# A change to a kernel

A Trainium2 kernel in raw Bass. Each change is traced through the code before it is run; then its result is given, and at the end why.

## The inputs

From the reference program:

~~~python
kernel_name = 'mk_metaformer_d1_conv_nchw256_f18715'
_drawn_inputs = setup_inputs
def setup_inputs(seed: int = 0):
    np.random.seed(seed)
    _w = jnp.asarray
    def _rec_inputs():
        import jax
        import jax.numpy as jnp
        _gk = jax.random.key(seed)
        x = -0.000929 + 1 * jax.random.normal(jax.random.fold_in(_gk, 1), (1, 256, 64, 64), jnp.float32)
        return x
    x = _rec_inputs()
    def _L0_conv_setup():
        import jax, jax.numpy as jnp
        import numpy as np
        N_FEAT = 256
        NUM_HEADS = 8
        EPS = 1e-12
        def _l2norm(t):
            n = jnp.linalg.norm(t, axis=-1, keepdims=True)
            return t / jnp.maximum(n, EPS)
        key = jax.random.key(seed)
        k1, k2, k3 = jax.random.split(key, 3)
        b, c, h, w = (1, N_FEAT, 64, 64)
        x = jax.random.normal(k1, (b, c, h, w), dtype=jnp.float32)
        w_qkv = jax.random.normal(k2, (3 * c, c), dtype=jnp.float32) * (1.0 / np.sqrt(c))
        w_proj = jax.random.normal(k3, (c, c), dtype=jnp.float32) * (1.0 / np.sqrt(c))
        temperature = jnp.ones((NUM_HEADS, 1, 1), dtype=jnp.float32)
        return {'x': x, 'w_qkv': w_qkv, 'w_proj': w_proj, 'temperature': temperature}
    _L0_conv_all = _L0_conv_setup()
    _L0_conv_in = {k: v for k, v in _L0_conv_all.items() if k in ('w_qkv', 'w_proj', 'temperature', )}
    del _L0_conv_all
    def _L0_ffn_setup():
        import jax, jax.numpy as jnp
        import numpy as np
        N_EXPERTS = 8
        TOP_K = 2
        key = jax.random.key(seed)
        ks = jax.random.split(key, 5)
        B, T, C, E, H = (8, 2048, 256, 8, 682)
        scale = 1.0 / np.sqrt(C)
        return {'x': jax.random.normal(ks[0], (B, T, C), dtype=jnp.float32), 'router_w': jax.random.normal(ks[1], (E, C), dtype=jnp.float32) * scale, 'w1': jax.random.normal(ks[2], (E, H, C), dtype=jnp.float32) * scale, 'w2': jax.random.normal(ks[3], (E, C, H), dtype=jnp.float32) * (1.0 / np.sqrt(H)), 'w3': jax.random.normal(ks[4], (E, H, C), dtype=jnp.float32) * scale}
    _L0_ffn_all = _L0_ffn_setup()
    _L0_ffn_in = {k: v for k, v in _L0_ffn_all.items() if k in ('router_w', 'w1', 'w2', 'w3', )}
    del _L0_ffn_all
    return {
        "x": x,
        "L0_conv_w_qkv": _L0_conv_in["w_qkv"],
        "L0_conv_w_proj": _L0_conv_in["w_proj"],
        "L0_conv_temperature": _L0_conv_in["temperature"],
        "L0_ffn_router_w": _L0_ffn_in["router_w"],
        "L0_ffn_w1": _L0_ffn_in["w1"],
        "L0_ffn_w2": _L0_ffn_in["w2"],
        "L0_ffn_w3": _L0_ffn_in["w3"],
    }
def setup_inputs(seed=0):
    import zlib
    import numpy as np
    out = dict(_drawn_inputs(seed))
    spreads = {'L0_conv_temperature': (1.0, 0.2)}
    factors = {}
    for name, (base, spread) in spreads.items():
        noise = np.random.default_rng([zlib.crc32(name.encode()), seed]).standard_normal(out[name].shape)
        drawn = base * np.exp(spread * noise) if base else spread * noise
        out[name] = jnp.asarray(drawn.astype(out[name].dtype))
    for name, factor in factors.items():
        out[name] = (out[name] * factor).astype(out[name].dtype)
    return out
~~~

## The kernel

This version passes the check below. Parts that the changes do not touch are left out, as marked.

~~~python
from contextlib import ExitStack
import concourse.bass as bass
from concourse import mybir
F32, F16, I32 = mybir.dt.float32, mybir.dt.float16, mybir.dt.int32
ACT = mybir.ActivationFunctionType
ALU = mybir.AluOpType
X = mybir.AxisListType.X
P = 128
C = 256
S = 4096
NH, D = 8, 32
CK = C // P
HALF = 4
W = 512
NW = S // W
NT = S // P
TW = W // P
E, H = 8, 682
HC = (H + P - 1) // P
HL = H - (HC - 1) * P
KR = 3 * D + 2
EPS_C, EPS_T, EPS_N = 1e-6, 1e-5, 1e-12
LO, HI = range(2)
R = S // C
RW = W // C
# ... lines 26 to 28 left out
def build(nc, x, wqkv, wproj, temp, rw, w1, w2, w3, out):
    x_v = x.rearrange("a (k p) h w -> p (a k) (h w)", p=P)
    out_v = out.rearrange("a (k p) h w -> p (a k) (h w)", p=P)
    with ExitStack() as ctx:
        def sb(name, shape, dt, c=ctx):
            return c.enter_context(nc.sbuf_tensor(name, shape, dt))
        def sem(name, c=ctx):
            return c.enter_context(nc.semaphore(name))
        ident = sb("ident", [P, P], F32)
        rwt = sb("rwt", [P, CK, E], F32)
        X1 = sb("X1", [P, NT, C], F32)
        ps = ctx.enter_context(nc.psum_tensor("ps", [P, 8, W], F32))
        with ExitStack() as ab:
            K8 = sb("K8", [P, NH, S], F16, ab)
            V = sb("V", [P, NT, C], F32, ab)
            Q8 = sb("Q8", [P, 2, HALF, W], F16, ab)
            QS = X1[:].rearrange("p t c -> p (t c)").bitcast(F16).rearrange("p (n a k w) -> p n a k w", n=NW, a=2, k=CK)
            wpt = sb("wpt", [P, CK, C], F32, ab)
            ones = sb("ones", [P, P], F32, ab)
            shh = sb("shh", [P, NH, 2], F16, ab)
            phase_a(nc, ab, sb, sem, ps, x_v, wqkv, wproj, temp, rw, ident, ones, rwt, wpt, K8, V, QS, shh, Q8, X1)
            phase_b(nc, sb, sem, ps, x_v, ident, ones, wpt, K8, V, QS, Q8, X1)
        phase_c(nc, sb, sem, ps, ident, rwt, X1, w1, w2, w3, out_v)
def phase_a(nc, ab, sb, sem, ps, x_v, wqkv, wproj, temp, rw, ident, ones, rwt, wpt, K8, V, QS, shh, Q8, X1):
    with ExitStack() as c:
# ... lines 54 to 65 left out
        x_in, w_in = sem("x_in", c), sem("w_in", c)
# ... lines 67 to 72 left out
        MEAN, VAR, QA, QB, NA, NB, VA, VB = range(8)
# ... lines 74 to 207 left out
def phase_b(nc, sb, sem, ps, x_v, ident, ones, wpt, K8, V, QS, Q8, X1):
    groups = group_plan()
    NG = len(groups)
    ACC, MISC = 6, 7
    with ExitStack() as c:
        NP = 3
# ... lines 214 to 218 left out
        O = sb("O", [P, TW, CK, HALF, D], F32, c)
        xres = sb("xres", [P, CK, W], F32, c)
        q_in, x_in = [sem(f"q_in{f}", c) for f in range(2)], sem("xr_in", c)
        scored, expd, pv_done = sem("scored", c), sem("expd", c), sem("pv_done", c)
        v_sum, g_sum, den_ps, den_rec, att_copied, att_ready, att_t = [sem(n, c) for n in ("v_sum", "g_sum", "den_ps", "den_rec", "att_copied", "att_ready", "att_t")]
        zeros, zeroed = sb("zeros", [P, W], F32, c), sem("zeroed", c)
# ... lines 225 to 241 left out
        VS = [len(steps(g)) for g in range(NG)]
        GS = [len(pool_steps(g)) for g in range(NG)]
        VH, GH = sum(VS), sum(GS)
        with nc.Block() as block:
            @block.sync
            def _(sp):
                def load_q(n, f):
                        for r, a in enumerate((1, 0, 1)):
                            for j in range(HALF):
                                sp.dma_start(Q8[r * D:(r + 1) * D, f, j, :],
                                             QS[j * D:(j + 1) * D, bass.ds(n, 1), a, f, :].rearrange("p b w -> p (b w)")).then_inc(q_in[f], 16)
                def load_x(at):
                    sp.dma_start(xres[:], x_v[:, :, bass.ds(at, W)]).then_inc(x_in, 16)
                load_q(0, 0)
                load_q(0, 1)
                load_x(0)
                with sp.Fori(0, NW - 1) as n:
                    chunk, at, added = sp.snap(n + 1), sp.snap((n + 1) * W), sp.snap(2 * n + 2)
                    read = [sp.snap(2 * NG * n + (f + 1) * NG) for f in range(2)]
                    for f in range(2):
                        sp.wait_ge(scored, read[f])
                        load_q(chunk, f)
                    sp.wait_ge(proj_ps, added)
                    load_x(at)
                sp.wait_ge(x_in, 16 * NW)
            def denominators(pe, n, f):
# ... lines 268 to 403 left out
def phase_c(nc, sb, sem, ps, ident, rwt, X1, w1, w2, w3, out_v):
    w1_v = w1.rearrange("(k p) e h -> p k e h", p=P)
    w3_v = w3.rearrange("(k p) e h -> p k e h", p=P)
    with ExitStack() as c:
        gates = sb("gates", [P, NT, E], F32, c)
        mean = sb("mean", [P, NT], F32, c)
        rs = sb("rs", [P, NT], F32, c)
        W1 = sb("W1", [P, CK, E, H], F32, c)
        W3 = sb("W3", [P, CK, E, H], F32, c)
        W2 = sb("W2", [P, E, HC, C], F32, c)
        w_in, wl = sem("w_inc", c), sem("wl", c)
        xt = sb("xt", [P, CK, P], F32, c)
        xhat = sb("xhat", [P, C], F32, c)
        route(nc, sb, sem, ps, ident, rwt, X1, gates, mean, rs, xt, xhat, W1, W2, W3, w1_v, w2, w3_v, w_in)
        sg = sb("sg", [P, H], F32, c)
        hh = sb("hh", [P, H], F32, c)
        hT = sb("hT", [P, HC, P], F32, c)
        fin = sb("fin", [P, C], F32, c)
        fo = sb("fo", [P, CK, P], F32, c)
        xn, t_ps, t_cp, h1_ps, h3_ps, sg_r, h_r, ht_ps, ht_cp, y_ps, fin_r, o_ps, o_cp, o_dma, yread, ones_ = [
            sem("c_" + n, c) for n in ("xn", "t_ps", "t_cp", "h1_ps", "h3_ps", "sg_r", "h_r", "ht_ps", "ht_cp", "y_ps", "fin_r", "o_ps", "o_cp", "o_dma", "yread", "ones")]
        A1, A3, AT, AY = 0, 2, 4, 6
        halves = [(0, W), (W, H)]
        rows = [P] * (HC - 1) + [HL]
        with nc.Block() as block:
            @block.vector
            def _(v):
                v.memset(fo[:, 0, 0:1], 0.0).then_inc(o_dma, 16)
                with v.Fori(0, NT) as t:
                    v.tensor_scalar(xhat[:], X1[:, bass.ds(t, 1), :].rearrange("p a c -> p (a c)"), mean[:, bass.ds(t, 1)], rs[:, bass.ds(t, 1)], ALU.subtract, ALU.mult).then_inc(xn, 1)
                    v.wait_ge(t_ps, t + 1)
                    v.tensor_copy(xt[:], ps[:, 7, 0:C].rearrange("p (k m) -> p k m", k=CK)).then_inc(t_cp, 1)
                    for e in range(E):
                        v.wait_ge(sg_r, E * t + e + 1)
                        v.wait_ge(h3_ps, E * t + e + 1)
                        for i, (a, b) in enumerate(halves):
                            m = v.scalar_tensor_tensor(hh[:, a:b], ps[:, A3 + i, 0:b - a], gates[:, bass.ds(t, 1), e], sg[:, a:b], ALU.mult, ALU.mult)
                            m.then_inc(h_r, 1)
                        v.wait_ge(ht_ps, E * t + e + 1)
                        v.tensor_copy(hT[:, 0:4], ps[:, AT].rearrange("p (k m) -> p k m", k=4)).then_inc(ht_cp, 1)
                        v.tensor_copy(hT[:, 4], ps[:, AT + 1, 0:P]).then_inc(ht_cp, 1)
                        v.tensor_copy(hT[0:HL, 5], ps[0:HL, AT + 1, P:2 * P]).then_inc(ht_cp, 1)
                    v.wait_ge(y_ps, t + 1)
                    v.tensor_tensor(fin[:], X1[:, bass.ds(t, 1), :].rearrange("p a c -> p (a c)"), ps[:, AY, 0:C], ALU.add).then_inc(fin_r, 1)
                    v.wait_ge(o_ps, t + 1)
                    v.wait_ge(o_dma, 16 * (t + 1))
                    v.tensor_copy(fo[:], ps[:, 7, C:2 * C].rearrange("p (k m) -> p k m", k=CK)).then_inc(o_cp, 1)
            @block.scalar
            def _(s):
                with s.Fori(0, NT) as t:
                    for e in range(E):
                        s.wait_ge(h1_ps, E * t + e + 1)
                        for i, (a, b) in enumerate(halves):
                            m = s.activation(sg[:, a:b], ps[:, A1 + i, 0:b - a], ACT.Silu)
                        m.then_inc(sg_r, 1)
                        s.wait_ge(h_r, 2 * (E * t + e + 1))
            @block.sync
            def _(sp):
                with sp.Fori(0, NT) as t:
                    at, ready = sp.snap(t * P), sp.snap(t + 1)
                    sp.wait_ge(o_cp, ready)
                    sp.dma_start(out_v[:, :, bass.ds(at, P)], fo[:]).then_inc(o_dma, 16)
                sp.wait_ge(o_dma, 16 * (NT + 1))
            @block.tensor
            def _(pe):
                with pe.Fori(0, NT) as t:
                    pe.wait_ge(xn, t + 1)
                    for k in range(CK):
                        m = pe.transpose(ps[:, 7, k * P:(k + 1) * P], xhat[:, k * P:(k + 1) * P], ident[:])
                    m.then_inc(t_ps, 1)
                    pe.wait_ge(t_cp, t + 1)
                    for e in range(E):
                        for bank, wt, s_ in ((A1, W1, h1_ps), (A3, W3, h3_ps)):
                            for i, (a, b) in enumerate(halves):
                                for k in range(CK):
                                    m = pe.matmul(ps[:, bank + i, 0:b - a], xt[:, k], wt[:, k, e, a:b], start=k == 0, stop=k == CK - 1)
                            m.then_inc(s_, 1)
                        pe.wait_ge(h_r, 2 * (E * t + e + 1))
                        for k in range(HC):
                            m = pe.transpose(ps[0:rows[k], AT + k // 4, (k % 4) * P:(k % 4 + 1) * P], hh[:, k * P:k * P + rows[k]], ident[:])
                        m.then_inc(ht_ps, 1)
                        pe.wait_ge(ht_cp, 3 * (E * t + e + 1))
                        for k in range(HC):
                            m = pe.matmul(ps[:, AY, 0:C], hT[0:rows[k], k], W2[0:rows[k], e, k, :], start=e == 0 and k == 0, stop=e == E - 1 and k == HC - 1)
                    m.then_inc(y_ps, 1)
                    pe.wait_ge(fin_r, t + 1)
                    for k in range(CK):
                        m = pe.transpose(ps[:, 7, C + k * P:C + (k + 1) * P], fin[:, k * P:(k + 1) * P], ident[:])
                    m.then_inc(o_ps, 1)
                    pe.wait_ge(o_cp, t + 1)
def route(nc, sb, sem, ps, ident, rwt, X1, gates, mean, rs, xt, xhat, W1, W2, W3, w1_v, w2, w3_v, w_in):
    with ExitStack() as c:
        st = sb("st", [P, NT, 6], F32, c)
        mv = sb("mv", [P, NT, 2], F32, c)
        lg = sb("lg", [P, NT, E], F32, c)
        pr = sb("pr", [P, NT, E], F32, c)
        m1 = sb("m1", [P, NT], F32, c)
        m2 = sb("m2", [P, NT], F32, c)
        mean2 = sb("mean2", [P, NT], F32, c)
        rev = sb("rev", [P, NT, E], F32, c)
        revi = sb("revi", [P, NT, E], I32, c)
        tmp = sb("tmp", [P, NT, E], F32, c)
        oh1 = sb("oh1", [P, NT, E], F32, c)
        oh2 = sb("oh2", [P, NT, E], F32, c)
        epst = sb("epst", [P, 1], F32, c)
        stat, var_r, std_r, xn, t_ps, t_cp, l_ps, l_cp, it, ex, mx, ch, eps_r = [sem("r_" + n, c) for n in (
            "stat", "var", "std", "xn", "t_ps", "t_cp", "l_ps", "l_cp", "it", "ex", "mx", "ch", "eps")]
        aggr = sem("r_aggr", c)
        B3 = [P, NT, E]
        with nc.Block() as block:
            @block.sync
            def _(sp):
                for e in range(E):
                    for k in range(CK):
                        sp.dma_start(W1[:, k, e, :], w1_v[:, k, e, :]).then_inc(w_in, 16)
                        sp.dma_start(W3[:, k, e, :], w3_v[:, k, e, :]).then_inc(w_in, 16)
                    sp.dma_start(W2[:, e, 0:HC - 1, :], w2[e, 0:(HC - 1) * P, :].rearrange("(k p) c -> p k c", p=P)).then_inc(w_in, 16)
                    sp.dma_start(W2[0:HL, e, HC - 1, :], w2[e, (HC - 1) * P:H, :]).then_inc(w_in, 16)
                sp.wait_ge(w_in, 16 * 6 * E)
            @block.gpsimd
            def _(g):
                g.iota(revi[:], pattern=[[0, NT], [-1, E]], base=E, channel_multiplier=0).then_inc(it, 1)
                g.memset(epst[:], EPS_T).then_inc(eps_r, 1)
            @block.vector
            def _(v):
                n_ch = [0]
                def chain(ins):
                    n_ch[0] += 1
                    ins.then_inc(ch, 1)
                    v.wait_ge(ch, n_ch[0])
# ... lines 534 to 539 left out
                v.tensor_copy(mean[:], mv[:, :, 0]).then_inc(var_r, 1)
                v.wait_ge(std_r, 1)
                chain(v.reciprocal(rs[:], rs[:]))
                with v.Fori(0, NT) as t:
                    v.tensor_scalar(xhat[:], X1[:, bass.ds(t, 1), :].rearrange("p a c -> p (a c)"), mean[:, bass.ds(t, 1)], rs[:, bass.ds(t, 1)], ALU.subtract, ALU.mult).then_inc(xn, 1)
                    v.wait_ge(t_ps, t + 1)
                    v.tensor_copy(xt[:], ps[:, 7, 0:C].rearrange("p (k m) -> p k m", k=CK)).then_inc(t_cp, 1)
                    v.wait_ge(l_ps, t + 1)
                    v.tensor_copy(lg[:, bass.ds(t, 1), :], ps[:, 6:7, 0:E]).then_inc(l_cp, 1)
                v.wait_ge(l_cp, NT)
                chain(v.tensor_reduce(m1[:], lg[:], X, ALU.max))
                chain(v.tensor_tensor(lg[:], lg[:], m1[:].rearrange("p (a b) -> p a b", b=1).broadcast_to(B3), ALU.subtract))
                v.memset(tmp[:, 0, 0:1], 0.0).then_inc(mx, 1)
                v.wait_ge(mx, 1)
                v.wait_ge(ex, 1)
                chain(v.tensor_reduce(m1[:], pr[:], X, ALU.add))
                chain(v.reciprocal(m1[:], m1[:]))
                chain(v.tensor_tensor(pr[:], pr[:], m1[:].rearrange("p (a b) -> p a b", b=1).broadcast_to(B3), ALU.mult))
                v.wait_ge(it, 1)
                chain(v.tensor_copy(rev[:], revi[:]))
                def pick(best, oh, probs):
                    chain(v.tensor_reduce(best[:], probs[:], X, ALU.max))
                    b = best[:].rearrange("p (a b) -> p a b", b=1).broadcast_to(B3)
                    chain(v.tensor_tensor(oh[:], probs[:], b, ALU.is_equal))
                    chain(v.tensor_tensor(oh[:], oh[:], rev[:], ALU.mult))
                    chain(v.tensor_reduce(mean2[:], oh[:], X, ALU.max))
                    chain(v.tensor_tensor(oh[:], rev[:], mean2[:].rearrange("p (a b) -> p a b", b=1).broadcast_to(B3), ALU.is_equal))
                pick(m1, oh1, pr)
                chain(v.tensor_scalar(tmp[:], oh1[:], -1.0, 1.0, ALU.mult, ALU.add))
                chain(v.tensor_tensor(tmp[:], tmp[:], pr[:], ALU.mult))
                chain(v.tensor_tensor(tmp[:], tmp[:], oh1[:], ALU.subtract))
                pick(m2, oh2, tmp)
                chain(v.tensor_tensor(mean2[:], m1[:], m2[:], ALU.add))
                chain(v.tensor_scalar(mean2[:], mean2[:], 1e-9, None, ALU.add))
                chain(v.reciprocal(mean2[:], mean2[:]))
                chain(v.tensor_tensor(oh1[:], oh1[:], oh2[:], ALU.add))
                chain(v.tensor_tensor(gates[:], oh1[:], pr[:], ALU.mult))
                chain(v.tensor_tensor(gates[:], gates[:], mean2[:].rearrange("p (a b) -> p a b", b=1).broadcast_to(B3), ALU.mult))
            @block.scalar
            def _(s):
                s.wait_ge(eps_r, 1)
                s.wait_ge(var_r, 1)
                s.activation(rs[:], mv[:, :, 1], ACT.Sqrt, bias=epst[:]).then_inc(std_r, 1)
                s.wait_ge(mx, 1)
                s.activation(pr[:], lg[:], ACT.Exp).then_inc(ex, 1)
            @block.tensor
            def _(pe):
                with pe.Fori(0, NT) as t:
                    pe.wait_ge(xn, t + 1)
                    for k in range(CK):
                        m = pe.transpose(ps[:, 7, k * P:(k + 1) * P], xhat[:, k * P:(k + 1) * P], ident[:])
                    m.then_inc(t_ps, 1)
                    pe.wait_ge(t_cp, t + 1)
                    for k in range(CK):
                        m = pe.matmul(ps[:, 6, 0:E], xt[:, k], rwt[:, k], start=k == 0, stop=k == CK - 1)
                    m.then_inc(l_ps, 1)
                    pe.wait_ge(l_cp, t + 1)
def kernel(**inputs):
# ... lines 598 to 612 left out
    for name, a in laid.items():
        a = np.ascontiguousarray(a)
        arrays[f"in_{name}"] = a
        args.append(nc.dram_tensor(f"in_{name}", a.shape, mybir.dt.from_np(a.dtype), kind="ExternalInput").ap())
    args.append(nc.dram_tensor("result", (1, C, 64, 64), F32, kind="ExternalOutput").ap())
# ... lines 618 to 621 left out
~~~

## The check

Each version is built for the chip and then run in the instruction-level simulator with its race detector on. The run must end, and the outputs must be finite and agree with the reference within bounds. A version can fail by a data race, a semaphore race, a deadlock, NaN or inf, wrong values, a read of memory that it has not written, or a refusal by the build. The simulator fills memory that was never written with NaN and refuses most reads of bytes that still belong to an earlier tile. The race detector takes semaphore waits and drains, with what follows from them, as order. Queue order serves between TensorE's matmuls and transposes, except in the row-tile case below; on another engine it does not order a compute instruction's write after an earlier compute instruction's read, whatever the distance. It also counts as data races, when nothing orders them, two engines on one PSUM bank and 32-partition quadrant, reads included; two matmuls from different row tiles of one tiling mode into one bank and quadrant; and two Pool instructions in which different Q7 cores both read or both write the same 16 partitions, the cores being counted from each operand's start partition. A wait on an engine's compute instruction covers its earlier compute instructions. Most reads of SBUF or PSUM bytes last written under another tensor's name are refused, padding included.

## Change 1, to the kernel above

~~~diff
--- before.py
+++ after.py
@@ -19,6 +19,8 @@
 HC = (H + P - 1) // P
 HL = H - (HC - 1) * P
 KR = 3 * D + 2
+NTS = (2 * S + E * (P - 1)) // P
+NS = (NTS + 1) * P
 EPS_C, EPS_T, EPS_N = 1e-6, 1e-5, 1e-12
 LO, HI = range(2)
 R = S // C
@@ -29,6 +31,8 @@
 def build(nc, x, wqkv, wproj, temp, rw, w1, w2, w3, out):
     x_v = x.rearrange("a (k p) h w -> p (a k) (h w)", p=P)
     out_v = out.rearrange("a (k p) h w -> p (a k) (h w)", p=P)
+    sorted_x = nc.dram_tensor("sorted_x", (NS, C), F32, kind="Internal").ap()
+    sorted_y = nc.dram_tensor("sorted_y", (NTS * P, C), F32, kind="Internal").ap()
     with ExitStack() as ctx:
         def sb(name, shape, dt, c=ctx):
             return c.enter_context(nc.sbuf_tensor(name, shape, dt))
@@ -47,8 +51,8 @@
             ones = sb("ones", [P, P], F32, ab)
             shh = sb("shh", [P, NH, 2], F16, ab)
             phase_a(nc, ab, sb, sem, ps, x_v, wqkv, wproj, temp, rw, ident, ones, rwt, wpt, K8, V, QS, shh, Q8, X1)
-            phase_b(nc, sb, sem, ps, x_v, ident, ones, wpt, K8, V, QS, Q8, X1)
-        phase_c(nc, sb, sem, ps, ident, rwt, X1, w1, w2, w3, out_v)
+            phase_b(nc, sb, sem, ps, x_v, ident, ones, wpt, K8, V, QS, Q8, X1, sorted_x)
+        phase_c(nc, sb, sem, ps, ident, rwt, X1, w1, w2, w3, sorted_x, sorted_y, out_v)
 def phase_a(nc, ab, sb, sem, ps, x_v, wqkv, wproj, temp, rw, ident, ones, rwt, wpt, K8, V, QS, shh, Q8, X1):
     with ExitStack() as c:
         work = sb("work", [P, 16, W], F32, c)
@@ -205,7 +209,7 @@
                         m.then_inc(v_ps, 1)
                     pe.wait_ge(v_ready, TW * (n + 1))
                     pe.wait_ge(n_std, 4 * (n + 1))
-def phase_b(nc, sb, sem, ps, x_v, ident, ones, wpt, K8, V, QS, Q8, X1):
+def phase_b(nc, sb, sem, ps, x_v, ident, ones, wpt, K8, V, QS, Q8, X1, sorted_x):
     groups = group_plan()
     NG = len(groups)
     ACC, MISC = 6, 7
@@ -221,7 +225,7 @@
         q_in, x_in = [sem(f"q_in{f}", c) for f in range(2)], sem("xr_in", c)
         scored, expd, pv_done = sem("scored", c), sem("expd", c), sem("pv_done", c)
         v_sum, g_sum, den_ps, den_rec, att_copied, att_ready, att_t = [sem(n, c) for n in ("v_sum", "g_sum", "den_ps", "den_rec", "att_copied", "att_ready", "att_t")]
-        zeros, zeroed = sb("zeros", [P, W], F32, c), sem("zeroed", c)
+        zeros, zeroed, cleared = sb("zeros", [P, W], F32, c), sem("zeroed", c), sem("cleared", c)
         proj_ps, x1_ready = sem("proj_ps", c), sem("x1_ready", c)
         def pool_takes(t, j):
             return j == HALF - 1
@@ -255,6 +259,9 @@
                 load_q(0, 0)
                 load_q(0, 1)
                 load_x(0)
+                sp.wait_ge(zeroed, 1)
+                for i in range(NTS + 1):
+                    sp.dma_start(sorted_x[i * P:(i + 1) * P, :], zeros[:, 0:C]).then_inc(cleared, 16)
                 with sp.Fori(0, NW - 1) as n:
                     chunk, at, added = sp.snap(n + 1), sp.snap((n + 1) * W), sp.snap(2 * n + 2)
                     read = [sp.snap(2 * NG * n + (f + 1) * NG) for f in range(2)]
@@ -264,6 +271,7 @@
                     sp.wait_ge(proj_ps, added)
                     load_x(at)
                 sp.wait_ge(x_in, 16 * NW)
+                sp.wait_ge(cleared, 16 * (NTS + 1))
             def denominators(pe, n, f):
                 pe.wait_ge(v_sum, (2 * n + f + 1) * VH)
                 pe.wait_ge(g_sum, (2 * n + f + 1) * GH)
@@ -401,129 +409,73 @@
                             else:
                                 g_.wait_ge(g_sum, base + k)
                                 g_.tensor_tensor(psums[:, 0], psums[:, 0], src, ALU.add).then_inc(g_sum, 1)
-def phase_c(nc, sb, sem, ps, ident, rwt, X1, w1, w2, w3, out_v):
-    w1_v = w1.rearrange("(k p) e h -> p k e h", p=P)
-    w3_v = w3.rearrange("(k p) e h -> p k e h", p=P)
+def phase_c(nc, sb, sem, ps, ident, rwt, X1, w1, w2, w3, sorted_x, sorted_y, out_v):
     with ExitStack() as c:
-        gates = sb("gates", [P, NT, E], F32, c)
-        mean = sb("mean", [P, NT], F32, c)
-        rs = sb("rs", [P, NT], F32, c)
-        W1 = sb("W1", [P, CK, E, H], F32, c)
-        W3 = sb("W3", [P, CK, E, H], F32, c)
+        gate = sb("gate", [P, 2, NT], F32, c)
+        slot = sb("slot", [P, 2, NT], I32, c)
+        expert = sb("expert", [1, NTS], I32, c)
+        W1 = sb("W1", [P, E, CK, H], F32, c)
+        W3 = sb("W3", [P, E, CK, H], F32, c)
         W2 = sb("W2", [P, E, HC, C], F32, c)
-        w_in, wl = sem("w_inc", c), sem("wl", c)
-        xt = sb("xt", [P, CK, P], F32, c)
-        xhat = sb("xhat", [P, C], F32, c)
-        route(nc, sb, sem, ps, ident, rwt, X1, gates, mean, rs, xt, xhat, W1, W2, W3, w1_v, w2, w3_v, w_in)
-        sg = sb("sg", [P, H], F32, c)
-        hh = sb("hh", [P, H], F32, c)
-        hT = sb("hT", [P, HC, P], F32, c)
-        fin = sb("fin", [P, C], F32, c)
-        fo = sb("fo", [P, CK, P], F32, c)
-        xn, t_ps, t_cp, h1_ps, h3_ps, sg_r, h_r, ht_ps, ht_cp, y_ps, fin_r, o_ps, o_cp, o_dma, yread, ones_ = [
-            sem("c_" + n, c) for n in ("xn", "t_ps", "t_cp", "h1_ps", "h3_ps", "sg_r", "h_r", "ht_ps", "ht_cp", "y_ps", "fin_r", "o_ps", "o_cp", "o_dma", "yread", "ones")]
-        A1, A3, AT, AY = 0, 2, 4, 6
-        halves = [(0, W), (W, H)]
-        rows = [P] * (HC - 1) + [HL]
-        with nc.Block() as block:
-            @block.vector
-            def _(v):
-                v.memset(fo[:, 0, 0:1], 0.0).then_inc(o_dma, 16)
-                with v.Fori(0, NT) as t:
-                    v.tensor_scalar(xhat[:], X1[:, bass.ds(t, 1), :].rearrange("p a c -> p (a c)"), mean[:, bass.ds(t, 1)], rs[:, bass.ds(t, 1)], ALU.subtract, ALU.mult).then_inc(xn, 1)
-                    v.wait_ge(t_ps, t + 1)
-                    v.tensor_copy(xt[:], ps[:, 7, 0:C].rearrange("p (k m) -> p k m", k=CK)).then_inc(t_cp, 1)
-                    for e in range(E):
-                        v.wait_ge(sg_r, E * t + e + 1)
-                        v.wait_ge(h3_ps, E * t + e + 1)
-                        for i, (a, b) in enumerate(halves):
-                            m = v.scalar_tensor_tensor(hh[:, a:b], ps[:, A3 + i, 0:b - a], gates[:, bass.ds(t, 1), e], sg[:, a:b], ALU.mult, ALU.mult)
-                            m.then_inc(h_r, 1)
-                        v.wait_ge(ht_ps, E * t + e + 1)
-                        v.tensor_copy(hT[:, 0:4], ps[:, AT].rearrange("p (k m) -> p k m", k=4)).then_inc(ht_cp, 1)
-                        v.tensor_copy(hT[:, 4], ps[:, AT + 1, 0:P]).then_inc(ht_cp, 1)
-                        v.tensor_copy(hT[0:HL, 5], ps[0:HL, AT + 1, P:2 * P]).then_inc(ht_cp, 1)
-                    v.wait_ge(y_ps, t + 1)
-                    v.tensor_tensor(fin[:], X1[:, bass.ds(t, 1), :].rearrange("p a c -> p (a c)"), ps[:, AY, 0:C], ALU.add).then_inc(fin_r, 1)
-                    v.wait_ge(o_ps, t + 1)
-                    v.wait_ge(o_dma, 16 * (t + 1))
-                    v.tensor_copy(fo[:], ps[:, 7, C:2 * C].rearrange("p (k m) -> p k m", k=CK)).then_inc(o_cp, 1)
-            @block.scalar
-            def _(s):
-                with s.Fori(0, NT) as t:
-                    for e in range(E):
-                        s.wait_ge(h1_ps, E * t + e + 1)
-                        for i, (a, b) in enumerate(halves):
-                            m = s.activation(sg[:, a:b], ps[:, A1 + i, 0:b - a], ACT.Silu)
-                        m.then_inc(sg_r, 1)
-                        s.wait_ge(h_r, 2 * (E * t + e + 1))
-            @block.sync
-            def _(sp):
-                with sp.Fori(0, NT) as t:
-                    at, ready = sp.snap(t * P), sp.snap(t + 1)
-                    sp.wait_ge(o_cp, ready)
-                    sp.dma_start(out_v[:, :, bass.ds(at, P)], fo[:]).then_inc(o_dma, 16)
-                sp.wait_ge(o_dma, 16 * (NT + 1))
-            @block.tensor
-            def _(pe):
-                with pe.Fori(0, NT) as t:
-                    pe.wait_ge(xn, t + 1)
-                    for k in range(CK):
-                        m = pe.transpose(ps[:, 7, k * P:(k + 1) * P], xhat[:, k * P:(k + 1) * P], ident[:])
-                    m.then_inc(t_ps, 1)
-                    pe.wait_ge(t_cp, t + 1)
-                    for e in range(E):
-                        for bank, wt, s_ in ((A1, W1, h1_ps), (A3, W3, h3_ps)):
-                            for i, (a, b) in enumerate(halves):
-                                for k in range(CK):
-                                    m = pe.matmul(ps[:, bank + i, 0:b - a], xt[:, k], wt[:, k, e, a:b], start=k == 0, stop=k == CK - 1)
-                            m.then_inc(s_, 1)
-                        pe.wait_ge(h_r, 2 * (E * t + e + 1))
-                        for k in range(HC):
-                            m = pe.transpose(ps[0:rows[k], AT + k // 4, (k % 4) * P:(k % 4 + 1) * P], hh[:, k * P:k * P + rows[k]], ident[:])
-                        m.then_inc(ht_ps, 1)
-                        pe.wait_ge(ht_cp, 3 * (E * t + e + 1))
-                        for k in range(HC):
-                            m = pe.matmul(ps[:, AY, 0:C], hT[0:rows[k], k], W2[0:rows[k], e, k, :], start=e == 0 and k == 0, stop=e == E - 1 and k == HC - 1)
-                    m.then_inc(y_ps, 1)
-                    pe.wait_ge(fin_r, t + 1)
-                    for k in range(CK):
-                        m = pe.transpose(ps[:, 7, C + k * P:C + (k + 1) * P], fin[:, k * P:(k + 1) * P], ident[:])
-                    m.then_inc(o_ps, 1)
-                    pe.wait_ge(o_cp, t + 1)
-def route(nc, sb, sem, ps, ident, rwt, X1, gates, mean, rs, xt, xhat, W1, W2, W3, w1_v, w2, w3_v, w_in):
+        route(nc, sb, sem, ps, ident, rwt, X1, gate, slot, expert, W1, W2, W3, w1, w2, w3, sorted_x)
+        experts(nc, sb, sem, ps, ident, expert, W1, W2, W3, sorted_x, sorted_y)
+        combine(nc, sb, sem, ps, ident, X1, gate, slot, sorted_y, out_v)
+def route(nc, sb, sem, ps, ident, rwt, X1, gate, slot, expert, W1, W2, W3, w1, w2, w3, sorted_x):
     with ExitStack() as c:
+        XH = sb("XH", [P, NT, C], F32, c)
         st = sb("st", [P, NT, 6], F32, c)
         mv = sb("mv", [P, NT, 2], F32, c)
+        rs = sb("rs", [P, NT, 1], F32, c)
+        xt = sb("xt", [P, CK, P], F32, c)
         lg = sb("lg", [P, NT, E], F32, c)
         pr = sb("pr", [P, NT, E], F32, c)
-        m1 = sb("m1", [P, NT], F32, c)
-        m2 = sb("m2", [P, NT], F32, c)
-        mean2 = sb("mean2", [P, NT], F32, c)
-        rev = sb("rev", [P, NT, E], F32, c)
-        revi = sb("revi", [P, NT, E], I32, c)
-        tmp = sb("tmp", [P, NT, E], F32, c)
-        oh1 = sb("oh1", [P, NT, E], F32, c)
-        oh2 = sb("oh2", [P, NT, E], F32, c)
+        best = sb("best", [P, NT, 1], F32, c)
+        best2 = sb("best2", [P, NT, 1], F32, c)
+        top = sb("top", [P, NT, 1], F32, c)
+        rev = sb("rev", [P, E], F32, c)
+        revi = sb("revi", [P, E], I32, c)
+        tile_no = sb("tile_no", [1, NTS], F32, c)
+        ended = sb("ended", [1, NTS], F32, c)
+        tile_noi = sb("tile_noi", [1, NTS], I32, c)
+        tmp = lg
+        oh = [sb(f"oh{i}", [P, NT, E], F32, c) for i in range(2)]
+        cnt = [pr, tmp]
+        before = sb("before", [P, P], F32, c)
+        ones = sb("ones_c", [P, P], F32, c)
+        tiles_f = sb("tiles_f", [P, 3, E], F32, c)
+        tiles_i = sb("tiles_i", [P, E], I32, c)
         epst = sb("epst", [P, 1], F32, c)
-        stat, var_r, std_r, xn, t_ps, t_cp, l_ps, l_cp, it, ex, mx, ch, eps_r = [sem("r_" + n, c) for n in (
-            "stat", "var", "std", "xn", "t_ps", "t_cp", "l_ps", "l_cp", "it", "ex", "mx", "ch", "eps")]
-        aggr = sem("r_aggr", c)
+        w_in, cst, stat, aggr, var_r, std_r, xn, t_ps, t_cp, l_ps, l_cp, ex, mx, ch, masks, ranks, slots, sent = [sem("r_" + n, c) for n in (
+            "w_in", "cst", "stat", "aggr", "var", "std", "xn", "t_ps", "t_cp", "l_ps", "l_cp", "ex", "mx", "ch", "masks", "ranks", "slots", "sent")]
         B3 = [P, NT, E]
+        TP, LG, RK, TOT = 7, 6, 5, 4
+        w1_v = w1.rearrange("(k p) e h -> p e k h", p=P)
+        w3_v = w3.rearrange("(k p) e h -> p e k h", p=P)
         with nc.Block() as block:
             @block.sync
             def _(sp):
                 for e in range(E):
-                    for k in range(CK):
-                        sp.dma_start(W1[:, k, e, :], w1_v[:, k, e, :]).then_inc(w_in, 16)
-                        sp.dma_start(W3[:, k, e, :], w3_v[:, k, e, :]).then_inc(w_in, 16)
+                    sp.dma_start(W1[:, e], w1_v[:, e]).then_inc(w_in, 16)
+                    sp.dma_start(W3[:, e], w3_v[:, e]).then_inc(w_in, 16)
                     sp.dma_start(W2[:, e, 0:HC - 1, :], w2[e, 0:(HC - 1) * P, :].rearrange("(k p) c -> p k c", p=P)).then_inc(w_in, 16)
                     sp.dma_start(W2[0:HL, e, HC - 1, :], w2[e, (HC - 1) * P:H, :]).then_inc(w_in, 16)
-                sp.wait_ge(w_in, 16 * 6 * E)
+                sp.wait_ge(w_in, 16 * 4 * E)
             @block.gpsimd
             def _(g):
-                g.iota(revi[:], pattern=[[0, NT], [-1, E]], base=E, channel_multiplier=0).then_inc(it, 1)
-                g.memset(epst[:], EPS_T).then_inc(eps_r, 1)
+                g.iota(revi[:], pattern=[[-1, E]], base=E, channel_multiplier=0).then_inc(cst, 1)
+                g.memset(epst[:], EPS_T).then_inc(cst, 1)
+                g.memset(ones[:], 1.0).then_inc(cst, 1)
+                g.memset(before[:], 0.0).then_inc(cst, 1)
+                g.wait_ge(cst, 4)
+                g.affine_select(out=before[:], in_=before[:], compare_op=ALU.is_ge, fill=1.0, base=0,
+                                pattern=[[-1, P]], channel_multiplier=1).then_inc(cst, 1)
+                g.wait_ge(cst, 5)
+                g.iota(tile_noi[:], pattern=[[1, NTS]], base=0, channel_multiplier=0).then_inc(cst, 1)
+                g.wait_ge(slots, 1)
+                for t in range(NT):
+                    for i in range(2):
+                        g.indirect_dma_start(sorted_x[:, :], bass.IndirectOffsetOnAxis(slot[:, i, t:t + 1], 0), XH[:, t, :], None).then_inc(sent, 16)
+                g.wait_ge(sent, 16 * 2 * NT)
             @block.vector
             def _(v):
                 n_ch = [0]
@@ -537,63 +489,283 @@
                     v.wait_ge(stat, t + 1)
                     v.bn_aggr(mv[:, t, :], st[:, t]).then_inc(aggr, 1)
                 v.wait_ge(aggr, NT)
-                v.tensor_copy(mean[:], mv[:, :, 0]).then_inc(var_r, 1)
+                v.tensor_copy(best[:, :, 0], mv[:, :, 0]).then_inc(var_r, 1)
                 v.wait_ge(std_r, 1)
                 chain(v.reciprocal(rs[:], rs[:]))
+                v.wait_ge(var_r, 1)
+                for t in range(NT):
+                    v.tensor_scalar(XH[:, t], X1[:, t], best[:, t], rs[:, t], ALU.subtract, ALU.mult).then_inc(xn, 1)
                 with v.Fori(0, NT) as t:
-                    v.tensor_scalar(xhat[:], X1[:, bass.ds(t, 1), :].rearrange("p a c -> p (a c)"), mean[:, bass.ds(t, 1)], rs[:, bass.ds(t, 1)], ALU.subtract, ALU.mult).then_inc(xn, 1)
                     v.wait_ge(t_ps, t + 1)
-                    v.tensor_copy(xt[:], ps[:, 7, 0:C].rearrange("p (k m) -> p k m", k=CK)).then_inc(t_cp, 1)
+                    v.tensor_copy(xt[:], ps[:, TP, 0:C].rearrange("p (k m) -> p k m", k=CK)).then_inc(t_cp, 1)
                     v.wait_ge(l_ps, t + 1)
-                    v.tensor_copy(lg[:, bass.ds(t, 1), :], ps[:, 6:7, 0:E]).then_inc(l_cp, 1)
+                    v.tensor_copy(lg[:, bass.ds(t, 1), :], ps[:, LG:LG + 1, 0:E]).then_inc(l_cp, 1)
                 v.wait_ge(l_cp, NT)
-                chain(v.tensor_reduce(m1[:], lg[:], X, ALU.max))
-                chain(v.tensor_tensor(lg[:], lg[:], m1[:].rearrange("p (a b) -> p a b", b=1).broadcast_to(B3), ALU.subtract))
-                v.memset(tmp[:, 0, 0:1], 0.0).then_inc(mx, 1)
-                v.wait_ge(mx, 1)
+                chain(v.tensor_reduce(best[:, :, 0], lg[:], X, ALU.max))
+                v.tensor_tensor(lg[:], lg[:], best[:].broadcast_to(B3), ALU.subtract).then_inc(mx, 1)
                 v.wait_ge(ex, 1)
-                chain(v.tensor_reduce(m1[:], pr[:], X, ALU.add))
-                chain(v.reciprocal(m1[:], m1[:]))
-                chain(v.tensor_tensor(pr[:], pr[:], m1[:].rearrange("p (a b) -> p a b", b=1).broadcast_to(B3), ALU.mult))
-                v.wait_ge(it, 1)
+                chain(v.tensor_reduce(best[:, :, 0], pr[:], X, ALU.add))
+                chain(v.reciprocal(best[:], best[:]))
+                chain(v.tensor_tensor(pr[:], pr[:], best[:].broadcast_to(B3), ALU.mult))
+                v.wait_ge(cst, 6)
                 chain(v.tensor_copy(rev[:], revi[:]))
-                def pick(best, oh, probs):
-                    chain(v.tensor_reduce(best[:], probs[:], X, ALU.max))
-                    b = best[:].rearrange("p (a b) -> p a b", b=1).broadcast_to(B3)
-                    chain(v.tensor_tensor(oh[:], probs[:], b, ALU.is_equal))
-                    chain(v.tensor_tensor(oh[:], oh[:], rev[:], ALU.mult))
-                    chain(v.tensor_reduce(mean2[:], oh[:], X, ALU.max))
-                    chain(v.tensor_tensor(oh[:], rev[:], mean2[:].rearrange("p (a b) -> p a b", b=1).broadcast_to(B3), ALU.is_equal))
-                pick(m1, oh1, pr)
-                chain(v.tensor_scalar(tmp[:], oh1[:], -1.0, 1.0, ALU.mult, ALU.add))
+                rev_b = rev[:].rearrange("p (a e) -> p a e", a=1).broadcast_to(B3)
+                def pick(val, mask, probs):
+                    chain(v.tensor_reduce(val[:, :, 0], probs[:], X, ALU.max))
+                    chain(v.tensor_tensor(mask[:], probs[:], val[:].broadcast_to(B3), ALU.is_equal))
+                    chain(v.tensor_tensor(mask[:], mask[:], rev_b, ALU.mult))
+                    chain(v.tensor_reduce(top[:, :, 0], mask[:], X, ALU.max))
+                    chain(v.tensor_tensor(mask[:], mask[:], top[:].broadcast_to(B3), ALU.is_equal))
+                pick(best, oh[0], pr)
+                chain(v.tensor_scalar(tmp[:], oh[0][:], -1.0, 1.0, ALU.mult, ALU.add))
                 chain(v.tensor_tensor(tmp[:], tmp[:], pr[:], ALU.mult))
-                chain(v.tensor_tensor(tmp[:], tmp[:], oh1[:], ALU.subtract))
-                pick(m2, oh2, tmp)
-                chain(v.tensor_tensor(mean2[:], m1[:], m2[:], ALU.add))
-                chain(v.tensor_scalar(mean2[:], mean2[:], 1e-9, None, ALU.add))
-                chain(v.reciprocal(mean2[:], mean2[:]))
-                chain(v.tensor_tensor(oh1[:], oh1[:], oh2[:], ALU.add))
-                chain(v.tensor_tensor(gates[:], oh1[:], pr[:], ALU.mult))
-                chain(v.tensor_tensor(gates[:], gates[:], mean2[:].rearrange("p (a b) -> p a b", b=1).broadcast_to(B3), ALU.mult))
+                chain(v.tensor_tensor(tmp[:], tmp[:], oh[0][:], ALU.subtract))
+                pick(best2, oh[1], tmp)
+                v.tensor_tensor(tmp[:], oh[0][:], oh[1][:], ALU.add).then_inc(masks, 1)
+                chain(v.tensor_tensor(top[:], best[:], best2[:], ALU.add))
+                chain(v.tensor_scalar(top[:], top[:], 1e-9, None, ALU.add))
+                chain(v.reciprocal(top[:], top[:]))
+                v.tensor_tensor(gate[:, 0], best[:, :, 0], top[:, :, 0], ALU.mult).then_inc(aggr, 1)
+                v.tensor_tensor(gate[:, 1], best2[:, :, 0], top[:, :, 0], ALU.mult).then_inc(aggr, 1)
+                v.wait_ge(ranks, 1)
+                tot = ps[:, TOT, 0:NT * E].rearrange("p (t e) -> p t e", t=NT)
+                chain(v.tensor_copy(cnt[0][:], tot))
+                cur, d = 0, 1
+                while d < NT:
+                    a, b = cnt[cur], cnt[1 - cur]
+                    chain(v.tensor_copy(b[:, 0:d], a[:, 0:d]))
+                    chain(v.tensor_tensor(b[:, d:NT], a[:, d:NT], a[:, 0:NT - d], ALU.add))
+                    cur, d = 1 - cur, 2 * d
+                total = cnt[cur]
+                chain(v.tensor_scalar(tiles_f[:, 0], total[:, NT - 1], float(P - 1), None, ALU.add))
+                chain(v.tensor_copy(tiles_i[:], tiles_f[:, 0]))
+                chain(v.tensor_scalar(tiles_i[:], tiles_i[:], P.bit_length() - 1, None, ALU.logical_shift_right))
+                chain(v.tensor_copy(tiles_f[:, 0], tiles_i[:]))
+                src, d = 0, 1
+                while d < E:
+                    chain(v.tensor_copy(tiles_f[:, 1 - src, 0:d], tiles_f[:, src, 0:d]))
+                    chain(v.tensor_tensor(tiles_f[:, 1 - src, d:E], tiles_f[:, src, d:E], tiles_f[:, src, 0:E - d], ALU.add))
+                    src, d = 1 - src, 2 * d
+                ends, base = tiles_f[:, src], tiles_f[:, 1 - src]
+                chain(v.tensor_copy(tile_no[:], tile_noi[:]))
+                chain(v.memset(ended[:], 0.0))
+                for e in range(E):
+                    chain(v.scalar_tensor_tensor(ended[:], tile_no[:], ends[0:1, e:e + 1], ended[:], ALU.is_ge, ALU.add))
+                v.tensor_scalar(expert[:], ended[:], float(E - 1), None, ALU.min).then_inc(aggr, 1)
+                chain(v.tensor_copy(tiles_f[:, 2], tiles_i[:]))
+                chain(v.tensor_tensor(base, ends, tiles_f[:, 2], ALU.subtract))
+                chain(v.tensor_scalar(base, base, float(P), None, ALU.mult))
+                other = cnt[1 - cur]
+                chain(v.tensor_tensor(other[:], total[:], tot, ALU.subtract))
+                chain(v.tensor_tensor(other[:], other[:], ps[:, RK, 0:NT * E].rearrange("p (t e) -> p t e", t=NT), ALU.add))
+                chain(v.tensor_tensor(other[:], other[:], base.rearrange("p (a e) -> p a e", a=1).broadcast_to(B3), ALU.add))
+                for i in range(2):
+                    chain(v.tensor_tensor(oh[i][:], oh[i][:], other[:], ALU.mult))
+                    chain(v.tensor_reduce(best[:, :, 0], oh[i][:], X, ALU.add))
+                    m = v.tensor_copy(slot[:, i], best[:, :, 0])
+                    if i == 0:
+                        chain(m)
+                    else:
+                        m.then_inc(slots, 1)
             @block.scalar
             def _(s):
-                s.wait_ge(eps_r, 1)
-                s.wait_ge(var_r, 1)
-                s.activation(rs[:], mv[:, :, 1], ACT.Sqrt, bias=epst[:]).then_inc(std_r, 1)
+                s.wait_ge(cst, 2)
+                s.wait_ge(aggr, NT)
+                s.activation(rs[:, :, 0], mv[:, :, 1], ACT.Sqrt, bias=epst[:]).then_inc(std_r, 1)
                 s.wait_ge(mx, 1)
                 s.activation(pr[:], lg[:], ACT.Exp).then_inc(ex, 1)
             @block.tensor
             def _(pe):
-                with pe.Fori(0, NT) as t:
+                for t in range(NT):
                     pe.wait_ge(xn, t + 1)
+                    if t:
+                        pe.wait_ge(l_cp, t)
                     for k in range(CK):
-                        m = pe.transpose(ps[:, 7, k * P:(k + 1) * P], xhat[:, k * P:(k + 1) * P], ident[:])
+                        m = pe.transpose(ps[:, TP, k * P:(k + 1) * P], XH[:, t, k * P:(k + 1) * P], ident[:])
                     m.then_inc(t_ps, 1)
                     pe.wait_ge(t_cp, t + 1)
                     for k in range(CK):
-                        m = pe.matmul(ps[:, 6, 0:E], xt[:, k], rwt[:, k], start=k == 0, stop=k == CK - 1)
+                        m = pe.matmul(ps[:, LG, 0:E], xt[:, k], rwt[:, k], start=k == 0, stop=k == CK - 1)
                     m.then_inc(l_ps, 1)
-                    pe.wait_ge(l_cp, t + 1)
+                pe.wait_ge(masks, 1)
+                pe.wait_ge(cst, 5)
+                both = tmp[:].rearrange("p t e -> p (t e)")
+                pe.matmul(ps[:, RK, 0:NT * E], before[:], both, start=True, stop=True)
+                pe.matmul(ps[:, TOT, 0:NT * E], ones[:], both, start=True, stop=True).then_inc(ranks, 1)
+def experts(nc, sb, sem, ps, ident, expert, W1, W2, W3, sorted_x, sorted_y):
+    with ExitStack() as c:
+        xs = sb("xs", [P, C], F32, c)
+        xt = sb("xt2", [P, CK, P], F32, c)
+        sg = sb("sg", [P, H], F32, c)
+        hh = sb("hh", [P, H], F32, c)
+        hT = sb("hT", [P, HC, P], F32, c)
+        y = sb("y", [P, C], F32, c)
+        x_in, t_ps, t_cp, h1_ps, h3_ps, sg_r, h_r, ht_ps, ht_cp, ht_cs, y_ps, y_cp, y_out = [sem("e_" + n, c) for n in (
+            "x_in", "t_ps", "t_cp", "h1_ps", "h3_ps", "sg_r", "h_r", "ht_ps", "ht_cp", "ht_cs", "y_ps", "y_cp", "y_out")]
+        A1, A3, AT, AY, AX = 0, 2, 4, 6, 7
+        halves = [(0, W), (W, H)]
+        rows = [P] * (HC - 1) + [HL]
+        with nc.Block() as block:
+            @block.sync
+            def _(sp):
+                sp.dma_start(xs[:], sorted_x[0:P, :]).then_inc(x_in, 16)
+                for i in range(2):
+                    sp.wait_ge(t_ps, i + 1)
+                    sp.dma_start(xs[:], sorted_x[(i + 1) * P:(i + 2) * P, :]).then_inc(x_in, 16)
+                with sp.Fori(2, NTS) as i:
+                    following, turned, copied, at = sp.snap((i + 1) * P), sp.snap(i + 1), sp.snap(i - 1), sp.snap((i - 2) * P)
+                    sp.wait_ge(t_ps, turned)
+                    sp.dma_start(xs[:], sorted_x[bass.ds(following, P), :]).then_inc(x_in, 16)
+                    sp.wait_ge(y_cp, copied)
+                    sp.dma_start(sorted_y[bass.ds(at, P), :], y[:]).then_inc(y_out, 16)
+                for i in (NTS - 2, NTS - 1):
+                    sp.wait_ge(y_cp, i + 1)
+                    sp.dma_start(sorted_y[i * P:(i + 1) * P, :], y[:]).then_inc(y_out, 16)
+                sp.wait_ge(y_out, 16 * NTS)
+                sp.wait_ge(x_in, 16 * (NTS + 1))
+            @block.tensor
+            def _(pe):
+                def turn_x(i):
+                    pe.wait_ge(x_in, 16 * (i + 1))
+                    for k in range(CK):
+                        m = pe.transpose(ps[:, AX, k * P:(k + 1) * P], xs[:, k * P:(k + 1) * P], ident[:])
+                    m.then_inc(t_ps, 1)
+                def expand(w, bank, e, done):
+                    for n, (a, b) in enumerate(halves):
+                        for k in range(CK):
+                            m = pe.matmul(ps[:, bank + n, 0:b - a], xt[:, k], w[:, bass.ds(e, 1), k, a:b].rearrange("p a h -> p (a h)"), start=k == 0, stop=k == CK - 1)
+                    m.then_inc(done, 1)
+                def turn_h(i):
+                    pe.wait_ge(h_r, 2 * (i + 1))
+                    for k in range(HC):
+                        m = pe.transpose(ps[0:rows[k], AT + k // 4, (k % 4) * P:(k % 4 + 1) * P], hh[:, k * P:k * P + rows[k]], ident[:])
+                    m.then_inc(ht_ps, 1)
+                def shrink(i, e):
+                    pe.wait_ge(ht_cp, 2 * (i + 1))
+                    pe.wait_ge(ht_cs, i + 1)
+                    for k in range(HC):
+                        m = pe.matmul(ps[:, AY, 0:C], hT[0:rows[k], k], W2[0:rows[k], bass.ds(e, 1), k, :].rearrange("p a c -> p (a c)"), start=k == 0, stop=k == HC - 1)
+                    m.then_inc(y_ps, 1)
+                def load_expert(i):
+                    return pe.value_load(expert[0:1, bass.ds(i, 1)], min_val=0, max_val=E - 1)
+                turn_x(0)
+                pe.wait_ge(t_cp, 1)
+                e0 = load_expert(0)
+                expand(W1, A1, e0, h1_ps)
+                expand(W3, A3, e0, h3_ps)
+                turn_x(1)
+                with pe.Fori(1, NTS) as i:
+                    e = load_expert(i)
+                    pe.wait_ge(t_cp, i + 1)
+                    pe.wait_ge(sg_r, i)
+                    expand(W1, A1, e, h1_ps)
+                    turn_h(i - 1)
+                    expand(W3, A3, e, h3_ps)
+                    turn_x(i + 1)
+                    shrink(i - 1, load_expert(i - 1))
+                turn_h(NTS - 1)
+                shrink(NTS - 1, load_expert(NTS - 1))
+            @block.scalar
+            def _(s):
+                def silu(i):
+                    s.wait_ge(h1_ps, i + 1)
+                    for n, (a, b) in enumerate(halves):
+                        m = s.activation(sg[:, a:b], ps[:, A1 + n, 0:b - a], ACT.Silu)
+                    m.then_inc(sg_r, 1)
+                def turned(i):
+                    s.wait_ge(ht_ps, i + 1)
+                    s.activation(hT[:, 0:4], ps[:, AT].rearrange("p (k m) -> p k m", k=4), ACT.Copy).then_inc(ht_cs, 1)
+                silu(0)
+                with s.Fori(1, NTS) as i:
+                    s.wait_ge(h_r, 2 * i)
+                    silu(i)
+                    turned(i - 1)
+                turned(NTS - 1)
+            @block.vector
+            def _(v):
+                def x_copy(i):
+                    v.wait_ge(t_ps, i + 1)
+                    v.tensor_copy(xt[:], ps[:, AX, 0:C].rearrange("p (k m) -> p k m", k=CK)).then_inc(t_cp, 1)
+                def gated(i):
+                    v.wait_ge(sg_r, i + 1)
+                    v.wait_ge(h3_ps, i + 1)
+                    for n, (a, b) in enumerate(halves):
+                        v.tensor_tensor(hh[:, a:b], sg[:, a:b], ps[:, A3 + n, 0:b - a], ALU.mult).then_inc(h_r, 1)
+                def turned(i):
+                    v.wait_ge(ht_ps, i + 1)
+                    v.tensor_copy(hT[:, 4], ps[:, AT + 1, 0:P]).then_inc(ht_cp, 1)
+                    v.tensor_copy(hT[0:HL, 5], ps[0:HL, AT + 1, P:2 * P]).then_inc(ht_cp, 1)
+                def y_copy(i, first=False):
+                    v.wait_ge(y_ps, i + 1)
+                    if not first:
+                        v.wait_ge(y_out, 16 * i)
+                    v.tensor_copy(y[:], ps[:, AY, 0:C]).then_inc(y_cp, 1)
+                x_copy(0)
+                gated(0)
+                v.wait_ge(h3_ps, 1)
+                x_copy(1)
+                v.wait_ge(ht_ps, 1)
+                turned(0)
+                v.wait_ge(h3_ps, 2)
+                gated(1)
+                x_copy(2)
+                y_copy(0, first=True)
+                with v.Fori(2, NTS) as i:
+                    turned(i - 1)
+                    gated(i)
+                    x_copy(i + 1)
+                    y_copy(i - 1)
+                turned(NTS - 1)
+                y_copy(NTS - 1)
+def combine(nc, sb, sem, ps, ident, X1, gate, slot, sorted_y, out_v):
+    NB = 4
+    with ExitStack() as c:
+        Y = sb("Y", [P, NB, 2, C], F32, c)
+        fin = sb("fin", [P, 2, C], F32, c)
+        fo = sb("fo", [P, 2, CK, P], F32, c)
+        y_in = [sem(f"y_in{b}", c) for b in range(NB)]
+        part, fin_r, o_ps, o_cp = [sem("f_" + n, c) for n in ("part", "fin_r", "o_ps", "o_cp")]
+        o_out = [sem(f"o_out{b}", c) for b in range(2)]
+        with nc.Block() as block:
+            @block.gpsimd
+            def _(g):
+                for t in range(NT):
+                    if t >= NB:
+                        g.wait_ge(fin_r, t - NB + 1)
+                    for i in range(2):
+                        g.indirect_dma_start(Y[:, t % NB, i, :], None, sorted_y[:, :], bass.IndirectOffsetOnAxis(slot[:, i, t:t + 1], 0)).then_inc(y_in[t % NB], 16)
+            @block.vector
+            def _(v):
+                for t in range(NT):
+                    v.wait_ge(y_in[t % NB], 32 * (t // NB + 1))
+                    if t >= 2:
+                        v.wait_ge(o_ps, t - 1)
+                    v.scalar_tensor_tensor(fin[:, t % 2], Y[:, t % NB, 0], gate[:, 0, t:t + 1], X1[:, t], ALU.mult, ALU.add).then_inc(part, 1)
+                    v.wait_ge(part, t + 1)
+                    v.scalar_tensor_tensor(fin[:, t % 2], Y[:, t % NB, 1], gate[:, 1, t:t + 1], fin[:, t % 2], ALU.mult, ALU.add).then_inc(fin_r, 1)
+            @block.tensor
+            def _(pe):
+                for t in range(NT):
+                    pe.wait_ge(fin_r, t + 1)
+                    if t >= 2:
+                        pe.wait_ge(o_cp, t - 1)
+                    for k in range(CK):
+                        m = pe.transpose(ps[:, t % 2, k * P:(k + 1) * P], fin[:, t % 2, k * P:(k + 1) * P], ident[:])
+                    m.then_inc(o_ps, 1)
+            @block.scalar
+            def _(s):
+                for t in range(NT):
+                    s.wait_ge(o_ps, t + 1)
+                    if t >= 2:
+                        s.wait_ge(o_out[t % 2], 16 * (t // 2))
+                    s.activation(fo[:, t % 2], ps[:, t % 2, 0:C].rearrange("p (k m) -> p k m", k=CK), ACT.Copy).then_inc(o_cp, 1)
+            @block.sync
+            def _(sp):
+                for t in range(NT):
+                    sp.wait_ge(o_cp, t + 1)
+                    sp.dma_start(out_v[:, :, t * P:(t + 1) * P], fo[:, t % 2]).then_inc(o_out[t % 2], 16)
+                for b in range(2):
+                    sp.wait_ge(o_out[b], 16 * (NT // 2))
 def kernel(**inputs):
     import numpy as np
     import concourse.bacc as bacc
~~~

### Trace

1. The diff, hunk by hunk.
 - Constants: `NTS`, `NS`.
 - `build`: DRAM buffers `sorted_x`, `sorted_y`, and new arguments.
 - `phase_b`: new semaphore `cleared`; 72 stores from `zeros[:, 0:C]` into `sorted_x`, and a closing wait.
 - `phase_c`: the dense loop goes. `gate`, `slot`, `expert` arrive, W1/W3 become [P, E, CK, H], and three subroutines are called.
 - `route`: `XH` for all tiles, masks, counts in PSUM banks 4 and 5, scans, scatter.
 - `experts`: 71 sorted tiles, banks 0-7, register-indexed weights.
 - `combine`: gather by `slot`, gate, residual, transpose in banks 0-1, store.

2. Sizes. `NTS` = (8192 + 1016)//128 = 71, and the sum of ceil(n_e/128) cannot exceed that. `NS` = 9216 rows = 72 tiles. The clear loop covers i = 0..71, so every row of `sorted_x` is written.

3. Clearing. `sp.wait_ge(zeroed, 1)` precedes the stores. The memset of `zeros` is in left-out lines; the name `zeroed` existed already. `sp.wait_ge(cleared, 16 * (NTS + 1))` is 1152 = 72 × 16, so the clears land before phase b ends and before any scatter.

4. Does `route` fit SBUF? In bytes per partition:
 - Outer: X1 32768 + ident 512 + rwt 64 = 33344.
 - Weights: 43648 × 2 + 49152 = 136448.
 - gate 256 + slot 256 + expert 284 = 796. Running total 170588.
 - Route: XH 32768, st 768, mv 256, rs 128, xt 1024, lg 1024, pr 1024, best/best2/top 384, rev/revi 64, three tile rows 852, oh 2048, before 512, ones 512, tiles_f 96, tiles_i 32, epst 4 = 41496.
 - Total 212084, against about 212,800. Rounding each tensor to 32 bytes adds 44, giving 212128.
 The Trainium skill's SBUF page gives about 208 KiB usable; about 700 bytes remain. It fits, narrowly.

5. Route constants. Pool increments `cst` in order: revi 1, epst 2, ones 3, before 4, then affine_select 5 after `g.wait_ge(cst, 4)`, and tile_noi 6. ScalarE waits 2, TensorE 5, VectorE 6; each covers what it reads. The select keeps 0 where p - j >= 0 and fills 1 where j > p, so the matmul sums over partitions strictly before the output partition.

6. Normalise. `best` receives the means with `var_r`, and `v.wait_ge(var_r, 1)` precedes the XH loop. ScalarE waits `aggr` at NT = 32, so mv is complete. The later increments 33-35 of `aggr` come from the same engine.
 Can `tensor_reduce(best...)` overwrite means still being read? `t_ps` = 32 follows TensorE's wait on `xn` = 32, so all XH reads are finished. Ordered.

7. Logit loop. At t = 0 TensorE fills bank 7, waits `t_cp` 1, and writes bank 6. At t = 1 it waits `l_cp` 1; at t = 31, `l_cp` 31. VectorE writes xt for t + 1 only after `l_ps` t + 1 has been waited for. No bank is shared in time.

8. Aliases: `tmp = lg`, `cnt = [pr, tmp]`. Exp reads lg after `mx`; VectorE writes it again only after `ex`. TensorE reads tmp as `both` after `masks`; the first scan write to tmp follows `v.wait_ge(ranks, 1)`. The two gate products increment only `aggr`, yet later `ch` waits lie after them on VectorE and cover them, so the later write of `best` is ordered.

9. Arithmetic of the slots. In `pick`, `mask * rev` has values 8..1, so its maximum is the first tied expert; equality gives a one-hot. The scan passes d = 1, 2, 4, 8, 16 flip `cur` five times, so total is tmp and the spare is pr. The expert scan flips three times: ends is row 1, base row 0. base = (ends - tiles) × 128. slot = earlier tiles' count + earlier partitions' count + base, distinct for every pair because the two experts of a token differ. All integers stay below 2^24. `expert` counts ends at or below the tile number and is capped at 7.
 The shift by 7 acts on an int32 tensor with an integer immediate. The Trainium skill's page on scalar operands says raw-bit mode takes a raw 32-bit immediate; the encoding of Python's 7 is the builder's, and an integer is the natural argument. Each combining instruction has at most one PSUM input (`tot` or bank 5).

10. Scatter. Pool waits `slots`, whose increment follows every VectorE write of XH and slot. Indices are distinct within and across the 64 DMAs, so no row is written twice. `sent` reaches 1024 = 16 × 64 before the block ends. Whether the detector uses actual rows is not printed; the actual rows are disjoint.

11. Experts, input side. Loads: tile 0, tiles 1 and 2 before the loop, tiles 3..71 inside; 72 in all, matching `16 * (NTS + 1)`. Each reload of xs waits for the `t_ps` of its last transpose. The last load, rows 9088-9215, is in bounds.
 `xt`: `x_copy(i+1)` waits `t_ps` i + 2, issued behind both expansions of tile i, so those reads are over. `turn_x(i+1)` writes bank 7 after `t_cp` i + 1.

12. Experts, middle. TensorE at i = 1 waits `t_cp` 2 and `sg_r` 1, writes banks 0-1, waits `h_r` 2, transposes to banks 4-5, and then writes banks 2-3, whose readers that `h_r` covered. At i = 35 the waits are 36, 35, 70; at i = 70, 71, 70, 140. ScalarE rewrites sg after `h_r` 2i; VectorE rewrites hh after `ht_ps` i. ScalarE reads bank 4 and VectorE bank 5. Overwriting hT waits `ht_ps`, which lies behind the previous shrink on TensorE.

13. Is bank 6 protected? `shrink(i-1)` has no wait on `y_cp`. It waits `ht_cp` 2i, incremented by VectorE's `turned(i-1)`. For shrink(1) that is `ht_cp` 4, from loop trip i = 2, which comes after `y_copy(0)`. For shrink(70), `ht_cp` 142 comes after `y_copy(69)`. A wait on an engine's compute instruction covers its earlier compute instructions, so this closes.

14. Could the experts deadlock? VectorE's prologue: x_copy(1) needs `t_ps` 2, given before TensorE's loop; turned(0) needs `ht_ps` 1, after `t_cp` 2. `y_copy(0)` needs shrink(0), which needs `ht_cs` 1 from ScalarE's first trip. SP at i = 2 needs `t_ps` 3 and `y_cp` 1, both by then produced. `y_copy(1)` needs `y_out` 16, SP's store at i = 2. At the end y_copy(69) needs 1104, reached by the store of tile 68 at i = 70; y_copy(70) needs 1120, reached by the first tail store. No cycle.

15. Combine. `y_in[b]` gets 32 per use, and Pool reuses a buffer after `fin_r` t - 3, hence after its wait: only the full count serves. fin waits `o_ps` t - 1, the banks `o_cp` t - 1, fo `o_out` 16 × (t // 2). Final count 16 × 16 per buffer. Applying the gate after W2 is linear, and X1 is the added residual as before.

16. Uninitialised reads. hT row 5 is read only at 0:42, as written; the last W2 block likewise. Padding rows of `sorted_x` are zero, so their outputs are finite, and all 71 tiles of `sorted_y` are written before the gather.

17. Weighing. No fault was followed to a failure. Remaining exposure is the margin of about 700 bytes, the integer shift immediate and the detector's view of concurrent scatters. The riskiest new access is bank 6, rewritten by `shrink` without its own wait; `pe.wait_ge(ht_cp, 2 * (i + 1))` closes it. The forecast is a pass.

Verdict before the run: it passes the check (chance of passing: 76 in 100).

### Result

The version passed the check.

## Why change 1 passed

A near version deadlocked:

~~~text
DeadlockException: Deadlock detected!
simulate(): machine quiescent with 14 timeline(s) still parked — deadlock:
  Core 0: DVE waits for PE, PE waits for SP, SP waits for DVE.
  The program has branches, so an instruction said to be still to come may never run.
  Core 0: DVE is stuck at I-4868 (TensorCopy, kernel.py:682): e_t_ps (Sem161) is 2 and must be >= 3. PE I-4701 (Matmult, kernel.py:625) would add 1, but comes 1 instruction after I-4700, where PE is stuck.
  Core 0: PE is stuck at I-4700 (Matmult, kernel.py:625): e_x_in (Sem160) is 32 and must be >= 48. SP I-4553 (DMACopy, kernel.py:615) adds 16 on each pass of its loop, and SP is stuck in th
~~~

From that version to this one:

~~~diff
--- before.py
+++ after.py
@@ -610,10 +610,16 @@
             def _(sp):
                 sp.dma_start(xs[:], sorted_x[0:P, :]).then_inc(x_in, 16)
-                with sp.Fori(0, NTS) as i:
-                    following, turned, copied, at = sp.snap((i + 1) * P), sp.snap(i + 1), sp.snap(i + 1), sp.snap(i * P)
+                for i in range(2):
+                    sp.wait_ge(t_ps, i + 1)
+                    sp.dma_start(xs[:], sorted_x[(i + 1) * P:(i + 2) * P, :]).then_inc(x_in, 16)
+                with sp.Fori(2, NTS) as i:
+                    following, turned, copied, at = sp.snap((i + 1) * P), sp.snap(i + 1), sp.snap(i - 1), sp.snap((i - 2) * P)
                     sp.wait_ge(t_ps, turned)
                     sp.dma_start(xs[:], sorted_x[bass.ds(following, P), :]).then_inc(x_in, 16)
                     sp.wait_ge(y_cp, copied)
                     sp.dma_start(sorted_y[bass.ds(at, P), :], y[:]).then_inc(y_out, 16)
+                for i in (NTS - 2, NTS - 1):
+                    sp.wait_ge(y_cp, i + 1)
+                    sp.dma_start(sorted_y[i * P:(i + 1) * P, :], y[:]).then_inc(y_out, 16)
                 sp.wait_ge(y_out, 16 * NTS)
                 sp.wait_ge(x_in, 16 * (NTS + 1))
~~~

The new `experts` pipeline could most easily have broken in its SP queue, which both feeds `xs` and stores `y`. VectorE issues `x_copy(2)` before `y_copy(0, first=True)`, so the first `y_cp` needs tile 2 loaded and turned. The rule comes from the code: a queue stopped at a wait does not reach its later DMAs.

In the near version, trip 0 loaded tile 1, then waited for `y_cp` 1 with the load of tile 2 still behind it, in trip 1. The message shows that ring: `e_x_in` is 32 and must be 48 for `turn_x(2)`, and `e_t_ps` is 2 and must be 3 for a VectorE copy, while SP waits for DVE. The text is cut before it names SP's semaphore, but `y_cp` is the only semaphore SP waits on there that VectorE increments.

This version loads tiles 1 and 2 ahead, and `copied = sp.snap(i - 1)` makes the stores lag by two. Trip i loads tile i + 1 and then needs `y_copy(i - 2)`, which stands behind `x_copy(i)`; tile i was already loaded. At i = 2 `y_cp` must be 1, at i = 70 it must be 69. The two tail stores need 70 and 71, making 71 stores, as `sp.wait_ge(y_out, 16 * NTS)` expects.

The trace in hindsight. Step 14 decided it: it walked the prologue, SP's trip at i = 2 and the tail, and found no cycle. Its "both by then produced" is right, but it omits the link that matters: `x_copy(2)` stands before `y_copy(0)`, so tile 2 must be loaded before SP waits for `y_cp` 1. Step 17 instead ranked bank 6 as the riskiest access.

Step 3 rested on the left-out memset of `zeros`, step 9 on how the builder encodes the shift immediate, and step 10 on the detector's view of the scatters. The pass settles all three for this check, and the fit of step 4 for this build; none of it is settled for a chip run (not run).

To carry over. When one queue both feeds a software pipeline and stores its results, check on the first trips that each wait for a result stands behind every load that the consumer needs before it produces that result.
